# A change to a kernel

A Trainium2 kernel in raw Bass. Each change is traced through the code before it is run; then its result is given, and at the end why.

## The inputs

The reference program's inputs, by name, type and shape:

~~~text
L0_attn_x: float32 [16, 256, 128]
L0_attn_Wq: float32 [128, 128]
L0_attn_bq: float32 [128]
L0_attn_Wl: float32 [128, 32]
L0_attn_bl: float32 [32]
L0_attn_Wk: float32 [32, 128]
L0_attn_bk: float32 [128]
L0_attn_Wv: float32 [32, 128]
L0_attn_bv: float32 [128]
L0_attn_Wo: float32 [128, 128]
L0_attn_bo: float32 [128]
L0_ffn_Wqkv: float32 [6, 128, 3072]
L0_ffn_q_scale: float32 [6, 64]
L0_ffn_k_scale: float32 [6, 64]
L0_ffn_Wo: float32 [6, 1024, 128]
L0_ffn_ln_g: float32 [6, 128]
L0_ffn_ln_b: float32 [6, 128]
L0_ffn_W1: float32 [6, 128, 682]
L0_ffn_b1: float32 [6, 682]
L0_ffn_W2: float32 [6, 341, 128]
L0_ffn_b2: float32 [6, 128]
L1_attn_in_proj_w: float32 [644, 128]
L1_attn_conv_w: float32 [384, 4]
L1_attn_conv_b: float32 [384]
L1_attn_init_states: float32 [4, 64, 64]
L1_attn_dt_bias: float32 [4]
L1_attn_A_log: float32 [4]
L1_attn_D: float32 [4]
L1_attn_norm_w: float32 [256]
L1_attn_out_proj_w: float32 [128, 256]
L1_ffn_wqkv: float32 [2, 128, 1536]
L1_ffn_q_scale: float32 [2, 64]
L1_ffn_k_scale: float32 [2, 64]
L1_ffn_wo: float32 [2, 512, 128]
L1_ffn_ln_g: float32 [2, 128]
L1_ffn_ln_b: float32 [2, 128]
L1_ffn_w1: float32 [2, 128, 682]
L1_ffn_b1: float32 [2, 682]
L1_ffn_w2: float32 [2, 341, 128]
L1_ffn_b2: float32 [2, 128]
~~~

## The kernel

This version passes the check below. Parts that the changes do not touch are left out, as marked.

~~~python
from contextlib import ExitStack
import concourse.bass as bass
from concourse import mybir
ALU = mybir.AluOpType
ACT = mybir.ActivationFunctionType
F32 = mybir.dt.float32
BF16 = mybir.dt.bfloat16
I32 = mybir.dt.int32
AX_X = mybir.AxisListType.X
P = 128
NCH = 8
B, S = 2, 256
T = B * S // P
HD = 64
PAD = 64
BLK = 64
HID = 341
NF = 3
FS = [P, P, HID - 2 * P]
CHUNK = 512
# ... lines 21 to 23 left out
M_HEADS, M_INNER, M_STATE, M_TAPS = 4, 256, 64, 4
M_Z, M_X, M_B, M_C, M_DT = 0, 256, 512, 576, 640
AT_WO, AT_X1, AT_SHIFT, AT_TURN, AT_NORM, AT_BACK, AT_XN, AT_FF, AT_W2, AT_XI = 3, 4, 5, 6, 7, 8, 9, 10, 13, 14
def known(v, k):
    return isinstance(v, int) and v == k
def below(v, k):
    return isinstance(v, int) and v < k
class Stage:
    def __init__(self, sem, a, tag, heads, window, layers, pre):
        self.H, self.W, self.LAYERS = heads, window, layers
        self.NK = window + BLK
        self.NQ = heads * HD // CHUNK
        self.J = 4 * self.NQ
# ... lines 37 to 39 left out
        self.QK = 2 * self.NQ
        self.wqkv, self.wo, self.w1, self.w2 = a[pre + "wqkv"], a[pre + "wo"], a[pre + "w1"], a[pre + "w2"]
        self.vec, self.rows, self.rot, self.mask = a[tag + "_vec"], a[tag + "_rows"], a[tag + "_rot"], a[tag + "_mask"]
# ... lines 43 to 55 left out
        self.proj_full = sem(f"{tag}_proj_full")
        self.sq_ready = sem(f"{tag}_sq_ready")
        self.sum_ready = sem(f"{tag}_sum_ready")
        self.rotated = sem(f"{tag}_rotated")
# ... lines 60 to 63 left out
        self.v_stored = sem(f"{tag}_v_stored")
# ... lines 65 to 74 left out
        self.ln_turned = sem(f"{tag}_ln_turned")
        self.ln_ready = sem(f"{tag}_ln_ready")
        self.ln_back = sem(f"{tag}_ln_back")
        self.xn_stored = sem(f"{tag}_xn_stored")
        self.a_full = sem(f"{tag}_a_full")
        self.g_full = sem(f"{tag}_g_full")
        self.gelu_ready = sem(f"{tag}_gelu_ready")
        self.hid_ready = sem(f"{tag}_hid_ready")
# ... lines 83 to 153 left out
        self.dve_step = sem("s_dve_step")
# ... lines 155 to 164 left out
        self.before = self.n
# ... lines 166 to 169 left out
def build(nc, a, out):
    ctx = ExitStack()
    with ctx:
        def sb(name, shape, dt=F32):
            return ctx.enter_context(nc.sbuf_tensor(name, shape, dt))
        def sem(name):
            return ctx.enter_context(nc.semaphore(name))
        BS = B * S
# ... lines 178 to 186 left out
        hT = sb("hT", [P, B, PAD + S])
        fT = sb("fT", [P, B, 1 + S])
        xnT = sb("xnT", [P, B * S])
        xin = sb("xin", [P, T, P])
        ln_h = sb("ln_h", [P, T, P])
# ... lines 192 to 196 left out
        proj = [ctx.enter_context(nc.psum_tensor(f"proj{i}", [P, CHUNK], F32)) for i in range(2)]
        turn = [ctx.enter_context(nc.psum_tensor(f"turn{i}", [P, CHUNK], F32)) for i in range(2)]
        sc = [ctx.enter_context(nc.psum_tensor(f"sc{i}", [P, CHUNK], F32)) for i in range(2)]
        ops = ctx.enter_context(nc.psum_tensor("ops", [P, CHUNK], F32))
        acc = ctx.enter_context(nc.psum_tensor("acc", [P, CHUNK], F32))
        NP_ = 4
        prob = [sb(f"prob{i}", [P, CHUNK]) for i in range(NP_)]
        probT = [sb(f"probT{i}", [P, CHUNK]) for i in range(2)]
# ... lines 205 to 214 left out
        rcs = sb("rcs", [P, 8 * CHUNK])
# ... lines 216 to 228 left out
        wqkv = sb("wqkv", [P, 3 * 16 * HD])
        wo = sb("wo", [P, 8, P])
        w1 = sb("w1", [P, 2 * HID])
        w2 = sb("w2", [P, NF, P])
        vec = sb("vec", [P, 9])
# ... lines 234 to 236 left out
        maskf = sb("maskf", [P, 2, BLK + 64])
        mask = sb("mask", [P, 2, CHUNK], BF16)
        sq = [part((15 - i) * BS, [CHUNK]) for i in range(2)]
        rc = [rcs[:, i * CHUNK:(i + 1) * CHUNK] for i in range(4)]
        rs = [rcs[:, (4 + i) * CHUNK:(5 + i) * CHUNK] for i in range(4)]
# ... lines 242 to 247 left out
        hid = part(10 * BS, [NF, BS])
# ... lines 249 to 282 left out
        def tile_of(t):
            return t // 2, slice(PAD + P * (t % 2), PAD + P * (t % 2) + P)
# ... lines 285 to 291 left out
        def _(sp):
# ... lines 293 to 308 left out
            def layers(c, consts):
                sp.dma_start(rot[:], c.rot).then_inc(consts, 16)
                sp.dma_start(maskf[:, :, 0:c.NK], c.mask).then_inc(consts, 16)
                inner = c.H * HD
                def load_rows(L):
                    sp.dma_start(rows[:], c.rows[L].rearrange("(o n) -> o n", o=1).to_broadcast([P, 4 * HD])).then_inc(c.w_rows, 16)
                def load_qkv(L):
                    sp.dma_start(wqkv[:, 0:3 * inner], c.wqkv[L]).then_inc(c.w_qkv, 16)
                def load_o(L):
                    sp.dma_start(wo[:, 0:c.H // 2, :], c.wo[L].rearrange("(c p) n -> p c n", p=P)).then_inc(c.w_o, 16)
                def load_ff(L):
                    sp.dma_start(w1[:], c.w1[L]).then_inc(c.w_1, 16)
                    sp.dma_start(w2[:, 0:2, :], c.w2[L, 0:2 * P, :].rearrange("(c p) n -> p c n", p=P)).then_inc(c.w_2, 16)
                    sp.dma_start(w2[0:FS[2], 2, :], c.w2[L, 2 * P:HID, :]).then_inc(c.w_2, 16)
                def load_vec(L):
                    sp.dma_start(vec[:], c.vec[L]).then_inc(c.w_vec, 16)
                for load in (load_rows, load_qkv, load_o, load_ff, load_vec):
                    load(0)
                with sp.Fori(1, c.LAYERS) as L:
# ... lines 328 to 330 left out
                    sp.wait_ge(c.proj_full, n * (T * c.J))
# ... lines 332 to 347 left out
        def _(pool):
            link = Chain(pool, s.pool_step)
            pool.memset(hT[:], 0.0).then_inc(s.zeroed, 1)
            pool.memset(fT[:], 0.0).then_inc(s.zeroed, 1)
# ... lines 352 to 358 left out
            def layers(c, consts):
                per = T * 2 * c.NQ
                pool.wait_ge(consts, 32)
                with pool.Fori(0, c.LAYERS) as L:
                    pool.wait_ge(c.w_rows, L * 16 + 16)
                    tables(c)
                    with pool.Fori(0, NCH) as ch:
                        n = L * NCH + ch
                        link.enter(n, per)
                        for t in range(T):
                            for m in range(2 * c.NQ):
                                k = t * 2 * c.NQ + m
                                i = k % 4
                                pool.wait_ge(c.rotated, n * per + k + 1)
# ... lines 373 to 394 left out
        def _(act):
# ... lines 396 to 399 left out
            with act.Fori(0, NCH) as ch:
                act.wait_ge(s.e_back, ch * 2 + 1)
                copy(xnT[:], turn[1][:]).then_inc(s.e_out, 1)
                act.wait_ge(s.a_q_full, ch + 1)
                act.activation(a_q, proj[0][:], ACT.Identity, bias=a_b[:, 0:1]).then_inc(s.a_q_st, 1)
                act.wait_ge(s.a_l_full, ch + 1)
                act.activation(a_lat, proj[1][0:LATENT, :], ACT.Identity, bias=a_b[0:LATENT, 3:4]).then_inc(s.a_l_st, 1)
                act.wait_ge(s.a_k_full, ch + 1)
                act.activation(a_k, sc[0][:], ACT.Identity, bias=a_b[:, 1:2]).then_inc(s.a_k_st, 1)
# ... lines 409 to 412 left out
                def a_pT(n):
                    act.wait_ge(s.a_pt, ch * 32 + n + 1)
                    if n >= 2:
                        act.wait_ge(s.a_o_full, ch * 32 + n - 1)
                    copy(probT[n % 2][:], turn[n % 2][:]).then_inc(s.a_pT_st, 1)
                def a_oT(t):
                    act.wait_ge(s.a_ot, ch * 4 + t + 1)
                    copy(oT[:, 0, t * P:(t + 1) * P], proj[t % 2][:, 0:P]).then_inc(s.a_oT_st, 1)
                for n in range(T * AG + 1):
                    if n < T * AG:
                        a_exp(n)
                    if n >= 1:
                        a_pT(n - 1)
                    if n >= AG + 3 and (n - 3) % AG == 0:
                        a_oT((n - 3) // AG - 1)
                a_oT(T - 1)
            def layers(c, before):
                QK = c.QK
                def shift(n):
                    if not known(n, 0):
                        act.wait_ge(c.proj_full, n * (T * c.J))
                    copy(hT[64:P, :, PAD + 1:PAD + S],
# ... lines 435 to 451 stand in the diff
                    src = turn[j % 2][:].rearrange("p (r t) -> p r t", t=P)
                    dst = kT[:, 4 * bank:4 * bank + 4, b, cols] if j % 2 else qT[:, 4 * bank:4 * bank + 4, t * P:(t + 1) * P]
                    copy(dst, src).then_inc(c.qk_stored, 1)
                def exp(u, t, g):
                    act.wait_ge(c.s_less_max, u * c.G + g + 1)
                    p = prob[(t * c.G + g) % NP_][:, 0:GH * c.NK]
                    act.activation(p, p, ACT.Exp).then_inc(c.p_ready, 1)
                def pT_store(u, t, g):
                    k = t * c.G + g
                    act.wait_ge(c.p_turned, u * c.G + g + 1)
                    if not (known(u, 0) and g < 2):
                        act.wait_ge(c.o_full, u * c.G + g - 1)
                    copy(probT[k % 2][0:c.NK, :], turn[g % 2][0:c.NK, :]).then_inc(c.pT_stored, 1)
                def oT_store(u, t):
                    for i in range(c.NO):
                        act.wait_ge(c.o_turned, u * c.NO + i + 1)
                        copy(oT[:, 4 * i:4 * i + 4, t * P:(t + 1) * P],
                             turn[i % 2][:].rearrange("p (r t) -> p r t", t=P)).then_inc(c.oT_stored, 1)
                def feed_forward(m, at):
                    if at == AT_SHIFT:
                        act.wait_ge(c.x1_ready, m + 1)
                        copy(fT[64:P, :, 2:1 + S],
                             x1[64:P, :].rearrange("p (b t) -> p b t", b=B)[:, :, 0:S - 1]).then_inc(c.h_bot2, 1)
# ... lines 475 to 481 stand in the diff
                        if i >= 2:
                            act.wait_ge(c.hid_ready, m * NF + i - 1)
                        act.activation(gg[i % 2][0:FS[i], :], turn[0][0:FS[i], :], ACT.Gelu,
                                       bias=vec[0:FS[i], 6 + i:7 + i]).then_inc(c.gelu_ready, 1)
                def body(n, last=False):
                    first = known(n, 0)
                    for t in range(T):
                        u = n * T + t
# ... lines 490 to 506 stand in the diff
                            if st >= c.G and nxt:
                                for j in range(c.NQ):
                                    qk_store(u + 1, (t + 1) % T, (st - c.G) * c.NQ + j)
                            if t == T - 2 and st == c.G + 1 and not last:
                                shift(n + 1)
                            if not first:
                                feed_forward(n - 1, at)
                act.wait_ge(s.x_ready, before)
# ... lines 515 to 521 stand in the diff
                body(0)
                with act.Fori(1, c.N - 1) as n:
                    body(n)
                body(c.N - 1, last=True)
                oT_store(c.N * T - 1, T - 1)
                for at in range(AT_XI + 1):
                    feed_forward(c.N - 1, at)
            act.wait_ge(s.zeroed, 3)
            act.wait_ge(s.ones_set, 3)
            layers(lb, NCH)
            act.wait_ge(s.m_in, 96)
            act.wait_ge(s.m_zeroed, 1)
            link(act.activation(m_eA[:], m_rows[:, 1, :], ACT.Exp))
            with act.Fori(0, NCH) as ch:
                link.enter(ch, 1)
                act.wait_ge(s.e_back, 2 * NCH + 2 * ch + 1)
                copy(xnT[:], turn[1][:]).then_inc(s.e_out, 1)
                act.wait_ge(s.m_nv_st, ch + 1)
                link(act.activation(m_e[:], m_nv[:], ACT.Exp))
                act.activation(m_e[:], m_e[:], ACT.Ln, bias=1.0).then_inc(s.m_ln, 1)
                for j in range(4):
                    rows_ = P if j < 2 else M_STATE
                    act.wait_ge(s.m_proj, ch * 4 + j + 1)
                    copy(m_cin[0:rows_, j, :, XP:XP + S],
                         (proj[0], proj[1], sc[0], sc[1])[j][0:rows_, :].rearrange("p (b t) -> p b t", b=B)).then_inc(s.m_cin_st, 1)
                for i in range(2):
                    act.wait_ge(s.m_zfull, ch * 2 + i + 1)
                    act.activation(m_z[:, 2 * i:2 * i + 2, :], proj[i][:].rearrange("p (u n) -> p u n", u=2),
                                   ACT.Silu).then_inc(s.m_z_st, 1)
                for j in range(4):
                    rows_ = P if j < 2 else M_STATE
                    act.wait_ge(s.m_conv, ch * 4 + j + 1)
                    act.activation(m_xc[0:rows_, j, :], m_cv[0:rows_, j, :], ACT.Silu,
                                   bias=m_cw[0:rows_, j, M_TAPS:M_TAPS + 1]).then_inc(s.m_xc_st, 1)
                act.wait_ge(s.m_cumf, ch + 1)
                act.activation(m_ecum[:], acc[:, 64:64 + T * M_HEADS], ACT.Exp).then_inc(s.m_ecum_st, 1)
                for n in range(B * M_HEADS):
# ... lines 559 to 561 left out
                    act.activation(m_L[n % 2], turn[n % 2][:, 0:3 * P], ACT.Exp).then_inc(s.m_L_st, 1)
                for t in range(T):
                    act.wait_ge(s.m_g, ch * 4 + t + 1)
                    act.activation(m_off[:, t, :], m_y[:, t, :], ACT.Square, accum_out=m_ss[:, t:t + 1]).then_inc(s.m_ssr, 1)
                for i in range(2):
                    act.wait_ge(s.m_yt, ch * 2 + i + 1)
                    act.activation(m_yT[:, i, :], turn[i][:], ACT.Copy, scale=m_nw[:, i:i + 1]).then_inc(s.m_yT_st, 1)
                link.leave(NCH)
            layers(ld, 2 * NCH)
            with act.Fori(0, NCH) as ch:
                act.wait_ge(s.fin_t, ch + 1)
                copy(out_sb[:], turn[0][:].rearrange("p (t d) -> p t d", d=P)).then_inc(s.fin_st, 1)
                act.wait_ge(s.out_done, 16 * ch + 16)
        @block.vector
        def _(dve):
# ... lines 577 to 586 left out
            def layer_norm(src):
                for t in range(T):
                    last = dve.bn_stats(ln_st[:, t, :], src[:, t * P:(t + 1) * P])
                link(last)
                even, odd = ln_st[:, :, 1], ln_st[:, :, 4]
                dve.tensor_tensor(ln_mv[:, 0, :], even, odd, ALU.add)
                dve.tensor_tensor(ln_mv[:, 1, :], even, odd, ALU.subtract)
                link(dve.tensor_tensor(ln_mv[:, 2, :], ln_st[:, :, 2], ln_st[:, :, 5], ALU.add))
                dve.tensor_scalar(ln_mv[:, 3, :], ln_mv[:, 0, :], 0.5, None, ALU.mult)
                dve.scalar_tensor_tensor(ln_mv[:, 4, :], ln_mv[:, 1, :], 0.25, ln_mv[:, 1, :], ALU.mult, ALU.mult)
                link(dve.tensor_scalar(ln_mv[:, 5, :], ln_mv[:, 2, :], 1.0 / P, 1e-5, ALU.mult, ALU.add))
                link(dve.tensor_tensor(nw_s[:, 0:T], ln_mv[:, 4, :], ln_mv[:, 5, :], ALU.add))
                rsqrt(nw_y[:, 0:T], nw_s[:, 0:T], nw_t[:, 0:T])
                for t in range(T):
                    last = dve.tensor_scalar(ln_h[:, t, :], src[:, t * P:(t + 1) * P], ln_mv[:, 3, t:t + 1], nw_y[:, t:t + 1],
                                             ALU.subtract, ALU.mult)
                return last
# ... lines 604 to 606 left out
            def finish(ch, norm):
# ... lines 608 to 610 left out
                layer_norm(turn[0][:]).then_inc(s.e_ready, 1)
                dve.wait_ge(s.e_back, norm)
                link(dve.tensor_scalar(xi_of(ch), turn[1][:], 1.0, None, ALU.mult))
                dve.sem_inc(s.x_ready, 1)
            FINISH = LN_STEPS + 1
            with dve.Fori(0, NCH) as ch:
                link.enter(ch, LN_STEPS + 1 + T * (A_HEADS // 2) + T + 1 + FINISH)
                dve.wait_ge(s.x_in, ch * 16 + 16)
                layer_norm(xin[:].rearrange("p t d -> p (t d)")).then_inc(s.e_ready, 1)
                dve.wait_ge(s.e_turned, ch * 2 + 1)
                link(dve.tensor_copy(xT[:], turn[0][:]))
# ... lines 622 to 626 left out
                for t in range(T):
                    dve.wait_ge(s.a_v_full, ch * 4 + t + 1)
                    dve.tensor_tensor(a_v[:, t, :, 0:A_HD],
                                      acc[:, t * P:(t + 1) * P].rearrange("p (h d) -> p h d", d=A_HD),
# ... lines 631 to 657 left out
                dve.wait_ge(s.a_acc, ch + 1)
                link(dve.scalar_tensor_tensor(xT[:], acc[:], a_b[:, 2:3], xT[:], ALU.add, ALU.add))
                finish(ch, 2 * ch + 2)
                link.leave(NCH)
            def layers(c, consts):
                QK = 2 * c.NQ
                dve.wait_ge(consts, 32)
                for i in range(2):
                    link(dve.tensor_copy(mask[:, i, 0:GH * c.NK].rearrange("p (h k) -> p h k", h=GH),
                                         maskf[:, i:i + 1, 0:c.NK].to_broadcast([P, GH, c.NK])))
                per = T * (1 + RSQRT) + T * c.G * 2 + LN_STEPS + NF + 1 + 1
                def shift(n):
                    if not known(n, 0):
                        dve.wait_ge(c.proj_full, n * (T * c.J))
                    dve.tensor_scalar(hT[0:64, :, PAD:PAD + S],
                                      xi_of(n % NCH)[0:64, :].rearrange("p (b t) -> p b t", b=B),
                                      1.0, None, ALU.mult).then_inc(c.h_top, 1)
                def rotate(u, t, j):
                    k = t * QK + j
                    dve.wait_ge(c.sq_ready, u * QK + j + 1)
                    dve.tensor_reduce(ssq[:, 8 * j:8 * j + 8], sq[k % 2].rearrange("p (h d) -> p h d", d=HD),
# ... lines 679 to 685 stand in the diff
                    dve.tensor_tensor(rc[k % 4].rearrange("p (h r d) -> p h r d", r=2, d=HD // 2), q, tab[0], ALU.mult)
                    dve.tensor_tensor(rs[k % 4].rearrange("p (h r d) -> p h r d", r=2, d=HD // 2), q[:, :, ::-1, :],
                                      tab[1], ALU.mult).then_inc(c.rotated, 1)
                def inverse_norms(u, t, early):
                    w = 8 * QK
                    dve.wait_ge(c.sum_ready, (u + 1) * QK)
                    link(dve.tensor_scalar(nw_s[:, 0:w], ssq[:, 0:w], 1e-24, None, ALU.max))
                    if not early:
                        dve.wait_ge(c.roped, (u - 1) * QK)
                    rsqrt(inv[t % 2][:, 0:w], nw_s[:, 0:w], nw_t[:, 0:w])
                    dve.sem_inc(c.inv_ready, 1)
                def less_max(u, t, g):
                    k = t * c.G + g
                    v = sc[g % 2][:, 0:GH * c.NK].rearrange("p (h k) -> p h k", h=GH)
                    dve.wait_ge(c.s_full, u * c.G + g + 1)
                    if not (known(u, 0) and g < 2):
                        dve.wait_ge(c.s_less_max, u * c.G + g - 1)
                    link(dve.tensor_reduce(nmax[k % 2][:], v, AX_X, ALU.max, negate=True))
                    if not below(u * c.G + g, NP_):
                        dve.wait_ge(c.p_turned, u * c.G + g - NP_ + 1)
                    dve.tensor_tensor(prob[k % NP_][:, 0:GH * c.NK].rearrange("p (h k) -> p h k", h=GH), v,
                                      nmax[k % 2][:].rearrange("p (h o) -> p h o", o=1).to_broadcast([P, GH, c.NK]),
                                      ALU.add).then_inc(c.s_less_max, 1)
                def normalise(u, t, g, early):
                    k = t * c.G + g
                    v = ops[:, 0:GH * (HD + 1)].rearrange("p (h d) -> p h d", d=HD + 1)
                    dve.wait_ge(c.o_full, u * c.G + g + 1)
                    if not (known(u, 0) and g < 2):
                        dve.wait_ge(c.o_ready, u * c.G + g - 1)
                    link(dve.reciprocal(rden[k % 2][:, 0:GH], v[:, :, HD]))
                    if g == 0 and not early:
                        dve.wait_ge(c.o_turned, (u - 1) * c.NO)
                    dst = o_tok[t % 2][:, 0:c.H * HD].rearrange("p (w j r d) -> p w r j d", j=GH, r=2, d=HD)[:, g // 2, g % 2]
                    dve.tensor_tensor(dst, v[:, :, 0:HD],
                                      rden[k % 2][:, 0:GH].rearrange("p (h o) -> p h o", o=1).to_broadcast([P, GH, HD]),
                                      ALU.mult).then_inc(c.o_ready, 1)
                def feed_forward(m, at):
                    if at == AT_X1:
                        dve.wait_ge(c.wo_full, m + 1)
                        link(dve.tensor_tensor(x1[:], acc[:], xi_of(m % NCH), ALU.add))
                        dve.sem_inc(c.x1_ready, 1)
                        dve.tensor_scalar(fT[0:64, :, 1:1 + S], x1[0:64, :].rearrange("p (b t) -> p b t", b=B),
# ... lines 728 to 740 stand in the diff
                        dve.wait_ge(c.w2_full, m + 1)
                        link(dve.scalar_tensor_tensor(xi_of(m % NCH), acc[:], vec[:, 2:3], x1[:], ALU.add, ALU.add))
                        dve.sem_inc(c.xi_ready, 1)
                def body(n, last=False):
                    first = known(n, 0)
                    for t in range(T):
                        u = n * T + t
                        nxt = t + 1 < T or not last
                        if t == T - 1 and nxt:
                            dve.wait_ge(c.tables, (n + 1) // NCH + 1)
                        for st in range(c.G + 2):
                            at = t * (c.G + 2) + st
# ... lines 753 to 761 stand in the diff
                            if t == T - 2 and st == c.G + 1 and not last:
                                shift(n + 1)
                            if not first:
                                feed_forward(n - 1, at)
                shift(0)
                dve.wait_ge(c.tables, 1)
                for j in range(QK):
                    rotate(0, 0, j)
                inverse_norms(0, 0, True)
                body(0)
                with dve.Fori(1, c.N - 1) as n:
                    link.enter(n - 1, per)
                    body(n)
                    link.leave(c.N - 2)
                body(c.N - 1, last=True)
                for at in range(AT_XI + 1):
                    feed_forward(c.N - 1, at)
            layers(lb, s.lb_c)
            dve.wait_ge(s.m_in, 96)
            with dve.Fori(0, NCH) as ch:
                link.enter(ch, 1 + LN_STEPS + 6 + 4 * M_TAPS + 2 + B + 2 * B + 2 * B + 1 + RSQRT + 1 + FINISH)
# ... lines 783 to 785 left out
                layer_norm(turn[0][:]).then_inc(s.e_ready, 1)
# ... lines 787 to 789 left out
                link(dve.tensor_tensor(m_v[:].rearrange("p (t h) -> p t h", h=M_HEADS),
                                       acc[:, 0:T * M_HEADS].rearrange("p (t h) -> p t h", h=M_HEADS),
# ... lines 792 to 818 left out
                for b in range(B):
                    dve.wait_ge(s.m_cbf, ch * 2 + b + 1)
                    link(dve.tensor_tensor(m_cb[:, b, :], proj[b][:, 0:3 * P], upper[:], ALU.mult))
# ... lines 822 to 838 left out
                for b in range(B):
                    dve.wait_ge(s.m_yf, ch * 8 + M_HEADS * (b + 1))
                    y = m_y[:, 2 * b:2 * b + 2, :]
                    link(dve.tensor_tensor(y, (ops, acc)[b][:].rearrange("p (t n) -> p t n", t=2), y, ALU.add))
# ... lines 843 to 851 left out
                link(dve.tensor_tensor(xT[:], acc[:], xT[:], ALU.add))
# ... lines 853 to 862 left out
        def _(pe):
            def mm(o, l, r, start=True, stop=True):
                return pe.matmul(o, l, r, start=start, stop=stop, skip_group_check=True)
            def turn_tiles(dst, src):
                for t in range(T):
                    last = pe.transpose(dst[:, t * P:(t + 1) * P], src(t), ident[:])
                return last
            def finish(done):
                pe.wait_ge(s.xT_ready, done)
                turn_tiles(turn[0], lambda t: xT[:, t * P:(t + 1) * P]).then_inc(s.e_turned, 1)
                pe.wait_ge(s.e_ready, 2 * done)
                turn_tiles(turn[1], lambda t: ln_h[:, t, :]).then_inc(s.e_back, 1)
            pe.wait_ge(s.c_in, 64)
            pe.wait_ge(s.a_in, 112)
            with pe.Fori(0, NCH) as ch:
                pe.wait_ge(s.x_in, ch * 16 + 16)
                turn_tiles(turn[0], lambda t: xin[:, t, :]).then_inc(s.e_turned, 1)
                pe.wait_ge(s.e_ready, ch * 2 + 1)
                turn_tiles(turn[1], lambda t: ln_h[:, t, :]).then_inc(s.e_back, 1)
                pe.wait_ge(s.e_out, ch + 1)
                mm(proj[0][:], a_wq[:], xnT[:]).then_inc(s.a_q_full, 1)
                mm(proj[1][0:LATENT, :], a_wl[:], xnT[:]).then_inc(s.a_l_full, 1)
                pe.wait_ge(s.a_l_st, ch + 1)
                mm(sc[0][:], a_wk[:], a_lat).then_inc(s.a_k_full, 1)
                for t in range(T):
                    last = mm(acc[:, t * P:(t + 1) * P], a_lat[:, t * P:(t + 1) * P], a_wv[:])
# ... lines 889 to 891 left out
                def a_scores(n):
# ... lines 893 to 896 left out
                    for i in range(2):
                        last = mm(sc[n % 2][:, i * S:(i + 1) * S], a_qm[:, 2 * g + i, t * P:(t + 1) * P],
                                  a_k[:, (t // 2) * S:(t // 2 + 1) * S])
                    last.then_inc(s.a_s_full, 1)
                def a_turn(n):
# ... lines 902 to 904 left out
                    for i in range(4):
                        last = pe.transpose(turn[n % 2][:, i * P:(i + 1) * P], prob[n % NP_][:, i * P:(i + 1) * P], ident[:])
                    last.then_inc(s.a_pt, 1)
                def a_values(n):
# ... lines 909 to 914 left out
                    for i in range(2):
                        h = 2 * g + i
                        for u in range(2):
                            last = mm(ops[:, h * (A_HD + 1):(h + 1) * (A_HD + 1)],
# ... lines 919 to 921 left out
                def a_out_turn(t):
                    pe.wait_ge(s.a_o, ch * 4 + t + 1)
                    pe.transpose(proj[t % 2][:, 0:P], o_tok[t % 2][:, 0:P], ident[:]).then_inc(s.a_ot, 1)
                def a_out(t):
                    pe.wait_ge(s.a_oT_st, ch * 4 + t + 1)
                    return mm(acc[:, t * P:(t + 1) * P], a_wo[:], oT[:, 0, t * P:(t + 1) * P])
                for n in range(T * AG + 2):
                    if n < T * AG:
                        a_scores(n)
                    if 1 <= n <= T * AG:
                        a_turn(n - 1)
                    if n >= 2:
                        a_values(n - 2)
                    if n >= AG + 3 and (n - 3) % AG == 0:
                        a_out_turn((n - 3) // AG - 1)
                    if n >= AG + 5 and (n - 5) % AG == 0:
                        a_out((n - 5) // AG - 1)
                a_out_turn(T - 1)
                a_out(T - 1).then_inc(s.a_acc, 1)
                finish(ch + 1)
                pe.wait_ge(s.x_ready, ch + 1)
            def layers(c):
                QK = c.QK
                inner = c.H * HD
                turn_free = [None, None]
                def take_turn(i, sem_, value):
# ... lines 948 to 971 stand in the diff
                    for i in range(4):
                        last = pe.transpose(turn[j % 2][:, i * P:(i + 1) * P], rc[(t * QK + j) % 4][:, i * P:(i + 1) * P], ident[:])
                    last.then_inc(c.qk_turned, 1)
                def scores(u, t, g):
                    if not (known(u, 0) and g < 2):
                        pe.wait_ge(c.s_less_max, u * c.G + g - 1)
                    if g == 0:
                        pe.wait_ge(c.qk_stored, (u + 1) * QK)
                    mm(sc[g % 2][:, 0:GH * c.NK], identb[:], mask[:, t % 2, 0:GH * c.NK], stop=False)
                    b, cols = tile_of(t)
                    for j in range(GH):
                        h = head_of(g, j)
                        r = slice(HD * (h % 2), HD * (h % 2) + HD)
                        for blk in range(2):
                            first = cols.start + BLK * blk - c.W
                            last = mm(sc[g % 2][BLK * blk:BLK * (blk + 1), j * c.NK:(j + 1) * c.NK],
                                      qT[r, h // 2, t * P + BLK * blk:t * P + BLK * (blk + 1)],
                                      kT[r, h // 2, b, first:first + c.NK], start=False)
                    last.then_inc(c.s_full, 1)
                def turn_p(u, t, g):
                    pe.wait_ge(c.p_ready, u * c.G + g + 1)
                    take_turn(g % 2, c.pT_stored, u * c.G + g + 1)
                    for j in range(GH):
                        last = pe.transpose(turn[g % 2][0:c.NK, j * P:(j + 1) * P],
                                            prob[(t * c.G + g) % NP_][:, j * c.NK:(j + 1) * c.NK], ident[:])
                    last.then_inc(c.p_turned, 1)
                def values(u, t, g):
                    pe.wait_ge(c.pT_stored, u * c.G + g + 1)
                    if g == 0:
                        pe.wait_ge(c.v_stored, (u + 1) * QK)
                    if not (known(u, 0) and g == 0):
                        pe.wait_ge(c.o_ready, u * c.G + g)
                    for j in range(GH):
                        h = head_of(g, j)
                        for blk in range(2):
                            last = mm(ops[BLK * blk:BLK * (blk + 1), j * (HD + 1):(j + 1) * (HD + 1)],
                                      probT[(t * c.G + g) % 2][0:c.NK, j * P + BLK * blk:j * P + BLK * (blk + 1)],
                                      vb[t % 2][0:c.NK, blk, h, :])
                    last.then_inc(c.o_full, 1)
                def turn_o(u, t):
                    pe.wait_ge(c.o_ready, (u + 1) * c.G)
                    for i in range(c.NO):
                        take_turn(i % 2, c.oT_stored, u * c.NO + i + 1)
                        for r in range(4):
                            last = pe.transpose(turn[i % 2][:, r * P:(r + 1) * P],
                                                o_tok[t % 2][:, (4 * i + r) * P:(4 * i + r + 1) * P], ident[:])
                        last.then_inc(c.o_turned, 1)
                def feed_forward(m, at):
                    if at == AT_WO:
                        pe.wait_ge(c.oT_stored, (m + 1) * T * c.NO)
                        pe.wait_ge(c.w_o, (m // NCH) * 16 + 16)
                        if not known(m, 0):
                            pe.wait_ge(c.xi_ready, m)
                        for r in range(c.H // 2):
                            last = mm(acc[:], wo[:, r, :], oT[:, r, :], start=(r == 0), stop=(r == c.H // 2 - 1))
                        last.then_inc(c.wo_full, 1)
# ... lines 1028 to 1051 stand in the diff
                    first = known(n, 0)
                    turn_free[0], turn_free[1] = (c.qk_stored, n * (T * QK) + QK - 1), (c.qk_stored, n * (T * QK) + QK)
                    for t in range(T):
                        u = n * T + t
                        nxt = t + 1 < T or not last
                        if t == T - 1 and nxt:
                            pe.wait_ge(c.w_qkv, ((n + 1) // NCH) * 16 + 16)
                            pe.wait_ge(c.h_top, n + 2)
                            pe.wait_ge(c.h_bot, n + 2)
                        for st in range(c.G + 2):
# ... lines 1062 to 1073 stand in the diff
                                    turn_qk(u + 1, (t + 1) % T, (st - c.G) * c.NQ + j)
                            if st >= 2:
                                values(u, t, st - 2)
                            if not first:
                                feed_forward(n - 1, at)
# ... lines 1079 to 1086 stand in the diff
                with pe.Fori(1, c.N - 1) as n:
                    body(n)
                body(c.N - 1, last=True)
                turn_o(c.N * T - 1, T - 1)
                for at in range(AT_XI + 1):
                    feed_forward(c.N - 1, at)
            pe.wait_ge(s.identb_ready, 1)
            layers(lb)
            pe.wait_ge(s.m_in, 96)
            with pe.Fori(0, NCH) as ch:
                pe.wait_ge(s.m_x, ch + 1)
                turn_tiles(turn[0], lambda t: xT[:, t * P:(t + 1) * P]).then_inc(s.e_turned, 1)
                pe.wait_ge(s.e_ready, 2 * NCH + 2 * ch + 1)
                turn_tiles(turn[1], lambda t: ln_h[:, t, :]).then_inc(s.e_back, 1)
                pe.wait_ge(s.e_out, NCH + ch + 1)
                for t in range(T):
                    last = mm(acc[:, t * M_HEADS:(t + 1) * M_HEADS], xnT[:, t * P:(t + 1) * P], m_win[:, M_DT:M_DT + M_HEADS])
                last.then_inc(s.m_dtf, 1)
                for bank, lo, n in ((proj[0], M_X, P), (proj[1], M_X + P, P), (sc[0], M_B, M_STATE), (sc[1], M_C, M_STATE)):
                    mm(bank[0:n, :], m_win[:, lo:lo + n], xnT[:]).then_inc(s.m_proj, 1)
                for i in range(2):
                    pe.wait_ge(s.m_cin_st, ch * 4 + i + 1)
                    for u in range(2):
                        t = 2 * i + u
                        last = mm(proj[i][:, u * M_INNER:(u + 1) * M_INNER], xnT[:, t * P:(t + 1) * P], m_win[:, M_Z:M_Z + M_INNER])
# ... lines 1112 to 1114 left out
                for t in range(T):
                    av = [m_a[:, u * M_HEADS:(u + 1) * M_HEADS] for u in range(T)]
                    o = acc[:, 64 + t * M_HEADS:64 + (t + 1) * M_HEADS]
                    if t % 2:
                        mm(o, ONE, av[t - 1], stop=False)
                    last = mm(o, U, av[t], start=(t % 2 == 0))
                last.then_inc(s.m_cumf, 1)
                def segments(n):
# ... lines 1123 to 1127 left out
                    o = turn[n % 2]
                    mm(o[:, 0:P], am[0], U)
                    mm(o[:, P:2 * P], am[1], U)
                    mm(o[:, 2 * P:3 * P], am[0], ONE, stop=False)
                    mm(o[:, 2 * P:3 * P], m_ab[:, b * M_HEADS + h, :], U, start=False).then_inc(s.m_df, 1)
# ... lines 1133 to 1146 left out
                for b in range(B):
                    for i, (ku, qu) in enumerate(((0, 0), (1, 1), (0, 1))):
                        last = mm(proj[b][:, i * P:(i + 1) * P], m_xc[0:M_STATE, 2, (2 * b + ku) * P:(2 * b + ku + 1) * P],
                                  m_xc[0:M_STATE, 3, (2 * b + qu) * P:(2 * b + qu + 1) * P])
                    last.then_inc(s.m_cbf, 1)
                for b in range(B):
                    pe.wait_ge(s.m_xdt_st, ch * 2 + b + 1)
                    for u in range(2):
                        last = mm(sc[b][:, u * M_INNER:(u + 1) * M_INNER], m_xc[0:M_STATE, 3, (2 * b + u) * P:(2 * b + u + 1) * P],
# ... lines 1156 to 1158 left out
                for n in range(B * M_HEADS):
# ... lines 1160 to 1163 left out
                    y = (ops, acc)[b]
                    M = m_M[n % 2]
                    xh = [m_xdt[:, 2 * b + u, h * HD:(h + 1) * HD] for u in range(2)]
                    mm(y[:, h * HD:(h + 1) * HD], M[:, 0:P], xh[0])
                    mm(y[:, M_INNER + h * HD:M_INNER + (h + 1) * HD], M[:, 2 * P:3 * P], xh[0], stop=False)
                    mm(y[:, M_INNER + h * HD:M_INNER + (h + 1) * HD], M[:, P:2 * P], xh[1], start=False).then_inc(s.m_yf, 1)
                pe.wait_ge(s.m_L_st, ch * 8 + B * M_HEADS)
                pe.wait_ge(s.m_yn, ch * 4 + T)
                for j in range(2):
                    for t in range(T):
                        last = pe.transpose(turn[j][:, t * P:(t + 1) * P], m_y[:, t, j * P:(j + 1) * P], ident[:])
                    last.then_inc(s.m_yt, 1)
                for j in range(2):
                    pe.wait_ge(s.m_yT_st, ch * 2 + j + 1)
                    last = mm(acc[:], m_wout[:, j, :], m_yT[:, j, :], start=(j == 0), stop=(j == 1))
# ... lines 1179 to 1181 left out
            with pe.Fori(0, NCH) as ch:
                pe.wait_ge(s.fin_x, ch + 1)
                turn_tiles(turn[0], lambda t: xT[:, t * P:(t + 1) * P]).then_inc(s.fin_t, 1)
                pe.wait_ge(s.fin_st, ch + 1)
def _rotary(np, window, n, head):
# ... lines 1187 to 1191 left out
    scale = base[None, :] ** ((np.arange(n, dtype=f) - n // 2) / f(window // 2))[:, None]
    scale = np.concatenate([scale, scale], -1)
    sign = np.concatenate([-np.ones(head // 2, f), np.ones(head // 2, f)])[None, :]
    cos, sin = np.cos(freq), np.sin(freq) * sign
    t = np.concatenate([cos * scale * f(8.0), sin * scale * f(8.0), cos / scale, sin / scale], -1).astype(f)
    return np.ascontiguousarray(t.reshape(n // 128, 128, 4 * head).transpose(1, 0, 2))
def _masks(np, window):
# ... lines 1199 to 1201 left out
    first = band | ((j < 0) & (np.arange(128)[:, None] < 64))
    return np.ascontiguousarray(np.stack([np.where(first, -1e30, 0.0), np.where(band, -1e30, 0.0)], 1).astype(np.float32))
def kernel(**inputs):
# ... lines 1205 to 1214 left out
    cols = np.zeros((128, 4), f)
    for i, n in enumerate(("bq", "bk", "bo")):
        cols[:, i] = inputs["L0_attn_" + n]
    cols[0:32, 3] = inputs["L0_attn_bl"]
    put("a_cols", cols)
# ... lines 1220 to 1225 left out
    for tag, pre, ins, names, window, heads in (
            ("lb", "L0f_", "L0_ffn_", ("Wqkv", "Wo", "W1", "W2"), 32, 16),
            ("ld", "L1f_", "L1_ffn_", ("wqkv", "wo", "w1", "w2"), 64, 8)):
        for n, m in zip(("wqkv", "wo", "w1", "w2"), names):
# ... lines 1230 to 1251 left out
    w, bias = np.asarray(inputs["L1_attn_conv_w"]), np.asarray(inputs["L1_attn_conv_b"])
    for j, (lo, n) in enumerate(((0, 128), (128, 128), (256, 64), (320, 64))):
        cw[0:n, j, 0:4] = w[lo:lo + n]
        cw[0:n, j, 4] = bias[lo:lo + n]
# ... lines 1256 to 1265 left out
~~~

## The check

Each version is built for the chip and then run in the instruction-level simulator with its race detector on. The run must end, and the outputs must be finite and agree with the reference within bounds. A version can fail by a data race, a semaphore race, a deadlock, NaN or inf, wrong values, a read of memory that it has not written, or a refusal by the build. The simulator fills memory that was never written with NaN and refuses most reads of bytes that still belong to an earlier tile.

## Change 1, to the kernel above

~~~diff
--- before.py
+++ after.py
@@ -435,17 +435,17 @@
                          xi_of(n % NCH)[64:P, :].rearrange("p (b t) -> p b t", b=B)[:, :, 0:S - 1]).then_inc(c.h_bot, 1)
                 def squares(u, t, j):
                     k = t * QK + j
-                    act.wait_ge(c.proj_full, u * c.J + j + 1)
+                    act.wait_ge(c.proj_full, u * c.J + 2 * j + 1)
                     if not (known(u, 0) and j < 2):
                         act.wait_ge(c.sum_ready, u * QK + j - 1)
-                    act.activation(sq[k % 2], proj[j % 2][:], ACT.Square).then_inc(c.sq_ready, 1)
+                    act.activation(sq[k % 2], proj[0][:], ACT.Square).then_inc(c.sq_ready, 1)
                 def v_store(u, t, j, early):
-                    act.wait_ge(c.proj_full, u * c.J + QK + j + 1)
+                    act.wait_ge(c.proj_full, u * c.J + 2 * j + 2)
                     if not early:
                         act.wait_ge(c.o_full, (u - 1) * c.G)
                     blk, bank = j // c.NQ, j % c.NQ
                     copy(vb[t % 2][0:c.NK, blk, 8 * bank:8 * bank + 8, 0:HD],
-                         proj[j % 2][0:c.NK, :].rearrange("p (h d) -> p h d", d=HD)).then_inc(c.v_stored, 1)
+                         proj[1][0:c.NK, :].rearrange("p (h d) -> p h d", d=HD)).then_inc(c.v_stored, 1)
                 def qk_store(u, t, j):
                     act.wait_ge(c.qk_turned, u * QK + j + 1)
                     bank, b, cols = j // 2, t // 2, tile_of(t)[1]
@@ -475,7 +475,7 @@
                     if at == AT_XN:
                         act.wait_ge(c.w_vec, (m // NCH) * 16 + 16)
                         act.wait_ge(c.ln_back, m + 1)
-                        act.activation(xnT[:], turn[1][:], ACT.Identity, bias=vec[:, 1:2], scale=vec[:, 0:1]).then_inc(c.xn_stored, 1)
+                        act.activation(xnT[:], acc[:], ACT.Identity, bias=vec[:, 1:2], scale=vec[:, 0:1]).then_inc(c.xn_stored, 1)
                     if AT_FF <= at < AT_FF + NF:
                         i = at - AT_FF
                         act.wait_ge(c.g_full, m * NF + i + 1)
@@ -490,17 +490,14 @@
                         nxt = t + 1 < T or not last
                         for st in range(c.G + 2):
                             at = t * (c.G + 2) + st
-                            if nxt:
-                                for j in range(2 * st, min(2 * st + 2, c.J)):
-                                    if j < QK:
-                                        squares(u + 1, (t + 1) % T, j)
-                                    else:
-                                        v_store(u + 1, (t + 1) % T, j - QK, first and t == 0)
+                            if nxt and st < QK:
+                                squares(u + 1, (t + 1) % T, st)
+                                v_store(u + 1, (t + 1) % T, st, first and t == 0)
                             if st < c.G:
                                 exp(u, t, st)
                             if 1 <= st <= c.G:
                                 pT_store(u, t, st - 1)
-                            if st == 1 and not (first and t == 0):
+                            if st == 2 and not (first and t == 0):
                                 if t == 1 and not first:
                                     act.wait_ge(c.wo_full, n)
                                 oT_store(u - 1, (t - 1) % T)
@@ -515,7 +512,6 @@
                 shift(0)
                 for j in range(QK):
                     squares(0, 0, j)
-                for j in range(QK):
                     v_store(0, 0, j, True)
                 for j in range(QK):
                     qk_store(0, 0, j)
@@ -679,7 +675,7 @@
                                       AX_X, ALU.add).then_inc(c.sum_ready, 1)
                     if not known(u, 0) and (QK == 4 or not known(u, 1)):
                         dve.wait_ge(c.qk_turned, u * QK + j - 3)
-                    q = proj[j % 2][:].rearrange("p (h r d) -> p h r d", r=2, d=HD // 2)
+                    q = proj[0][:].rearrange("p (h r d) -> p h r d", r=2, d=HD // 2)
                     kind = 2 * HD * (j % 2)
                     tab = [rots[:, t % 2:t % 2 + 1, kind + i * HD:kind + (i + 1) * HD].rearrange("p o (r d) -> p o r d", r=2)
                            .to_broadcast([P, 8, 2, HD // 2]) for i in range(2)]
@@ -728,13 +724,13 @@
                                           1.0, None, ALU.mult).then_inc(c.h_top2, 1)
                     if at == AT_NORM:
                         dve.wait_ge(c.ln_turned, m + 1)
-                        layer_norm(turn[0][:]).then_inc(c.ln_ready, 1)
+                        layer_norm(acc[:]).then_inc(c.ln_ready, 1)
                     if AT_FF <= at < AT_FF + NF:
                         i = at - AT_FF
                         dve.wait_ge(c.w_vec, (m // NCH) * 16 + 16)
                         dve.wait_ge(c.a_full, m * NF + i + 1)
                         dve.wait_ge(c.gelu_ready, m * NF + i + 1)
-                        link(dve.scalar_tensor_tensor(hid[0:FS[i], i, :], turn[1][0:FS[i], :], vec[0:FS[i], 3 + i:4 + i],
+                        link(dve.scalar_tensor_tensor(hid[0:FS[i], i, :], acc[0:FS[i], :], vec[0:FS[i], 3 + i:4 + i],
                                                       gg[i % 2][0:FS[i], :], ALU.add, ALU.mult))
                         dve.sem_inc(c.hid_ready, 1)
                     if at == AT_XI:
@@ -753,9 +749,9 @@
                             if st < c.G:
                                 less_max(u, t, st)
                             if nxt:
-                                for j in range(2 * st, min(2 * st + 2, QK)):
-                                    rotate(u + 1, (t + 1) % T, j)
-                                if st == c.NQ - 1:
+                                if st < QK:
+                                    rotate(u + 1, (t + 1) % T, st)
+                                if st == QK - 1:
                                     inverse_norms(u + 1, (t + 1) % T, first and t == 0)
                             if st >= 2:
                                 normalise(u, t, st - 2, first and t < 2)
@@ -948,24 +944,20 @@
                     if turn_free[i] is not None:
                         pe.wait_ge(*turn_free[i])
                     turn_free[i] = (sem_, value)
-                def project(u, t, j):
-                    if j >= 2:
-                        i = j - 2
-                        if i < QK:
-                            pe.wait_ge(c.rotated, u * QK + i + 1)
-                        else:
-                            pe.wait_ge(c.v_stored, u * QK + i - QK + 1)
-                    elif not known(u, 0):
-                        pe.wait_ge(c.v_stored, u * QK + j - 1)
+                def project_qk(u, t, j):
+                    if not (known(u, 0) and j == 0):
+                        pe.wait_ge(c.rotated, u * QK + j)
                     b, cols = tile_of(t)
-                    if j < QK:
-                        o = (j % 2) * inner + (j // 2) * CHUNK
-                        mm(proj[j % 2][:], hT[:, b, cols], wqkv[:, o:o + CHUNK]).then_inc(c.proj_full, 1)
-                    else:
-                        blk, bank = (j - QK) // c.NQ, (j - QK) % c.NQ
-                        first = cols.start + BLK * blk - c.W
-                        o = 2 * inner + bank * CHUNK
-                        mm(proj[j % 2][0:c.NK, :], hT[:, b, first:first + c.NK], wqkv[:, o:o + CHUNK]).then_inc(c.proj_full, 1)
+                    o = (j % 2) * inner + (j // 2) * CHUNK
+                    mm(proj[0][:], hT[:, b, cols], wqkv[:, o:o + CHUNK]).then_inc(c.proj_full, 1)
+                def project_v(u, t, j):
+                    if not (known(u, 0) and j == 0):
+                        pe.wait_ge(c.v_stored, u * QK + j)
+                    b, cols = tile_of(t)
+                    blk, bank = j // c.NQ, j % c.NQ
+                    first = cols.start + BLK * blk - c.W
+                    o = 2 * inner + bank * CHUNK
+                    mm(proj[1][0:c.NK, :], hT[:, b, first:first + c.NK], wqkv[:, o:o + CHUNK]).then_inc(c.proj_full, 1)
                 def turn_qk(u, t, j):
                     pe.wait_ge(c.roped, u * QK + j + 1)
                     take_turn(j % 2, c.qk_stored, u * QK + j + 1)
@@ -1028,24 +1020,23 @@
                     if at == AT_TURN:
                         pe.wait_ge(c.h_top2, m + 1)
                         pe.wait_ge(c.h_bot2, m + 1)
-                        take_turn(0, c.ln_ready, m + 1)
-                        turn_tiles(turn[0], lambda t: fT[:, t // 2, 1 + P * (t % 2):1 + P * (t % 2) + P]).then_inc(c.ln_turned, 1)
+                        turn_tiles(acc, lambda t: fT[:, t // 2, 1 + P * (t % 2):1 + P * (t % 2) + P]).then_inc(c.ln_turned, 1)
                     if at == AT_BACK:
                         pe.wait_ge(c.ln_ready, m + 1)
-                        take_turn(1, c.xn_stored, m + 1)
-                        turn_tiles(turn[1], lambda t: ln_h[:, t, :]).then_inc(c.ln_back, 1)
+                        turn_tiles(acc, lambda t: ln_h[:, t, :]).then_inc(c.ln_back, 1)
                     if AT_FF <= at < AT_FF + NF:
                         i = at - AT_FF
                         pe.wait_ge(c.w_1, (m // NCH) * 16 + 16)
                         pe.wait_ge(c.xn_stored, m + 1)
                         take_turn(0, c.gelu_ready, m * NF + i + 1)
                         mm(turn[0][0:FS[i], :], w1[:, HID + i * P:HID + i * P + FS[i]], xnT[:]).then_inc(c.g_full, 1)
-                        take_turn(1, c.hid_ready, m * NF + i + 1)
-                        mm(turn[1][0:FS[i], :], w1[:, i * P:i * P + FS[i]], xnT[:]).then_inc(c.a_full, 1)
+                        if i > 0:
+                            pe.wait_ge(c.hid_ready, m * NF + i)
+                        mm(acc[0:FS[i], :], w1[:, i * P:i * P + FS[i]], xnT[:]).then_inc(c.a_full, 1)
                     if at == AT_W2:
                         pe.wait_ge(c.w_2, (m // NCH) * 32 + 32)
+                        pe.wait_ge(c.hid_ready, m * NF + NF)
                         for i in range(NF):
-                            pe.wait_ge(c.hid_ready, m * NF + i + 1)
                             last = mm(acc[:], w2[0:FS[i], i, :], hid[0:FS[i], i, :], start=(i == 0), stop=(i == NF - 1))
                         last.then_inc(c.w2_full, 1)
                 def body(n, last=False):
@@ -1062,12 +1053,12 @@
                             at = t * (c.G + 2) + st
                             if st < c.G:
                                 scores(u, t, st)
-                            if nxt:
-                                for j in range(2 * st, min(2 * st + 2, c.J)):
-                                    project(u + 1, (t + 1) % T, j)
+                            if nxt and st < QK:
+                                project_qk(u + 1, (t + 1) % T, st)
+                                project_v(u + 1, (t + 1) % T, st)
                             if 1 <= st <= c.G:
                                 turn_p(u, t, st - 1)
-                            if st == 1 and not (first and t == 0):
+                            if st == 2 and not (first and t == 0):
                                 turn_o(u - 1, (t - 1) % T)
                             if st >= c.G and nxt:
                                 for j in range(c.NQ):
@@ -1079,8 +1070,9 @@
                 pe.wait_ge(c.w_qkv, 16)
                 pe.wait_ge(c.h_top, 1)
                 pe.wait_ge(c.h_bot, 1)
-                for j in range(c.J):
-                    project(0, 0, j)
+                for j in range(QK):
+                    project_qk(0, 0, j)
+                    project_v(0, 0, j)
                 for j in range(QK):
                     turn_qk(0, 0, j)
                 body(0)
~~~

### Trace

1. Hunks, in order.
 - ACT `squares` and `v_store`: new `proj_full` values, and fixed banks `proj[0]` for q/k and `proj[1]` for v.
 - ACT AT_XN reads `acc` instead of `turn[1]`.
 - ACT body: one square and one v store per stage while `st < QK`. `oT_store` moves from stage 1 to stage 2.
 - ACT prologue interleaves the two.
 - DVE `rotate` reads `proj[0]`.
 - DVE layer norm and `hid` read `acc`.
 - DVE body: one rotate per stage, with `inverse_norms` at `st == QK - 1`.
 - PE `project` splits into `project_qk` (waits `rotated`) and `project_v` (waits `v_stored`).
 - PE AT_TURN, AT_BACK and the `a` matmul write `acc` without `take_turn`. W2 takes one `hid_ready` wait up front.
 - PE body and prologue follow, with `turn_o` at stage 2.

2. Sizes. lb has 16 heads: NQ=2, QK=4, J=8. ld has 8 heads: NQ=1, QK=2, J=4. `normalise` places 4 heads per group; with GH=4, G is 4 and 2, so a tile has 6 or 4 stages. The definitions of G and NO are left out; their uses fit G=4, NO=2 and G=2, NO=1.

3. Do the `proj_full` counts match? PE issues qk0, v0, qk1, v1 and so on, so qk j completes as count u*J+2j+1 and v j as u*J+2j+2. For lb at u=0 the values are 1,2 / 3,4 / 5,6 / 7,8. For u=5, j=3 they are 47 and 48. ld at u=1 has 5,6 / 7,8. These equal the ACT waits. The total per tile is still J, so `n * (T * c.J)` in `shift` and SP keeps its meaning. The Trainium skill's tensor page has matmuls completing in program order.

4. Is `proj[0]` free at each write? `project_qk(u,t,j)` waits `rotated >= u*QK + j`, which is the rotate of the preceding qk, including the previous tile's last when j=0. That rotate waited `sq_ready`, and its last read of the bank carries the `rotated` increment, so both ACT's and DVE's reads have ended. u=0, j=0 has no predecessor inside the layer. PE gets there only after `h_top` and `h_bot`, which follow the previous phase. Closed.

5. Is `proj[1]` free? `project_v` waits `v_stored >= u*QK + j`, again the preceding store: u=0, j=3 waits 3 and u=1, j=0 waits 4. Rows 0:NK are written and the same rows read. QK stores are made per tile (2 blocks × NQ), so `values` waiting `(u+1)*QK` is right.

6. Can the per-stage schedule deadlock? At stage 3 of a middle lb tile, PE `project_qk(u+1,3)` needs rotate 2. DVE does that at stage 2 after `less_max(2)`, whose scores PE issued at the head of stage 2. Rotate 2 needs square 2, which heads ACT's stage 2 and needs only `proj_full` and `sum_ready` of square 0. `v_store(u+1,0)` now waits `o_full >= u*G` at stage 0. PE's last values of tile u-1 come at stage G+1 of the preceding tile, already issued, and their `pT_stored` comes from ACT stage G. No cycle. In the prologue PE waits `rotated >= 1` before qk1. ACT does square 0, v 0, square 1, and DVE rotates as squares arrive.

7. Does later `inverse_norms` starve `turn_qk`? lb does it at stage 3 after rotate 3, and PE first needs `roped` at stage 4. ld does it at stage 1, needed at stage 2. DVE's `rotate(u+1,3)` waits `qk_turned >= 4(u+1)`, tile u's turns, issued a tile earlier. The wait `roped >= u*QK` is for the previous tile. `ssq` is read at stage QK-1 under `link`, before the next tile's reduces. The number of linked instructions per body does not change, so `per` holds. Most of Pool's body is left out, but its `rotated` count order is untouched.

8. Turn banks at stage 2. PE does `turn_p(1)` into turn[1], then `turn_o`: i=0 into turn[0] after `pT_stored` of g=0, i=1 into turn[1] after `pT_stored` of g=1. ACT stage 2 stores pT 1 and then oT, so both waits are met. For ld `turn_qk` j=0 follows in the same stage and takes turn[0] after `oT_stored`; ACT's order is pT, oT, qk, which matches. The body ends with `turn_qk` as the last user of both banks (lb j=2,3; ld j=0,1). That fits the preset `QK - 1` and `QK`.

9. WO at `at`=3 needs all oT of layer-chunk m. `turn_o` of its last tile is at t=0, stage 2, one stage ahead for both lb and ld. oT tile 0 of the next chunk is stored at t=1 after `wo_full >= n`; PE issued WO at 3, before `at` 8 (lb) or 6 (ld). Closed.

10. The `acc` chain, m-th pass.
 - WO writes after `xi_ready >= m`.
 - DVE reads it for x1, then increments `h_top2`. AT_TURN waits `h_top2 >= m+1`, so the read has ended.
 - DVE layer norm waits `ln_turned`, and its last `acc` read carries `ln_ready`. AT_BACK waits that.
 - ACT reads after `ln_back` and increments `xn_stored`. The first `a` matmul waits it.
 - `a` i=1 waits `hid_ready >= 3m+1`, i=2 waits 3m+2, W2 waits 3m+3.
 
 Every rewrite is behind the last reader, including the quieter case i=0, where `xn_stored` is the guard.

11. Stale accumulation bits in `acc`? The `a` matmuls use start=True, and so does W2 at i=0. By the Trainium skill's PSUM page, that clears the bank's bits on the quadrants written. W2 writes all 128 partitions, so an 85-row `a` result cannot leak in. DVE's `hid` takes one PSUM input (`acc`) and one SBUF input (`gg`), which is legal.

12. turn[0] now passes from turn_qk, turn_o or the preceding `g` directly to `g`, whose `take_turn` waits that user. At lb stage 10 (t=1, st=4) ACT does `qk_store` before its feed-forward, so the wait clears. turn[1] no longer carries feed-forward data. Mamba reuses it after oT or pT stores that PE has already waited for.

13. hT reuse: `shift(n+1)` at t=T-2, stage G+1 waits all T*J projections. The last are issued at stage QK-1 (3 or 1), earlier than G+1 (5 or 3). PE takes the new hT only after `h_top` and `h_bot` at t=T-1.

14. No fault follows from the printed lines. The riskiest new access is the chain of transposes and `a` matmuls in `acc` between WO and W2. It is closed by `h_top2`, `ln_ready`, `xn_stored`, the `hid_ready` waits before `a` i=1 and i=2, and `pe.wait_ge(c.hid_ready, m * NF + NF)`. The forecast is a pass, with a remainder of doubt for the left-out Pool and SP lines.

Verdict before the run: it passes the check (chance of passing: 88 in 100).

### Result

The version passed the check.

## Why change 1 passed

A near version failed with a data race:

~~~text
PsumBankConflict: PSUM bank conflict (core 0): PE WRITE(acc) and the earlier DVE READ(acc) both use PSUM bank 7, partitions 0-31, and nothing orders them: the earlier instruction is DVE instruction #1489 and engine PE is only synchronized with DVE instructions through #1488.
[cut]
~~~

From that version to this one:

~~~diff
--- before.py
+++ after.py
@@ -1036,6 +1036,6 @@
                     if at == AT_W2:
                         pe.wait_ge(c.w_2, (m // NCH) * 32 + 32)
+                        pe.wait_ge(c.hid_ready, m * NF + NF)
                         for i in range(NF):
-                            pe.wait_ge(c.hid_ready, m * NF + i + 1)
                             last = mm(acc[:], w2[0:FS[i], i, :], hid[0:FS[i], i, :], start=(i == 0), stop=(i == NF - 1))
                         last.then_inc(c.w2_full, 1)
~~~

The change puts the transposes, layer-norm input and `a` products between WO and W2 into `acc`. The weakest point is the last handover. DVE reads `acc` to form `hid` for i=2, and W2's first matmul, `start=(i == 0)`, then overwrites the bank.

The `a` matmul for i=2 waits only for `hid_ready` 3m+2, so it covers the reads for i=0 and i=1. For m=0, the near version's first W2 matmul waits for 1, which was already reached. Nothing there covers the i=2 read. The passing line `pe.wait_ge(c.hid_ready, m * NF + NF)` waits for 3 before any write. DVE increments only after `link(dve.scalar_tensor_tensor(... acc[0:FS[i], :] ...))`.

The message gives PE WRITE(acc) against DVE READ(acc) in bank 7, with PE synchronized through #1488 but not #1489. It does not name the source lines; likely the pair is W2's i=0 matmul and an i=2 `hid` read, since moving this wait is the only difference.

In the kernel before the change, `a` stood in `turn[1]`. The per-i waits then protected only `hid`, and `acc` had no `hid` reader. The rule comes from the message and from the Trainium skill's PSUM page: two engines' accesses to one bank and quadrant must be ordered. The simulator's pass proves nothing about a chip, and no chip run is shown.

The trace in hindsight. The forecast was right. Step 10 decided it: "`a` i=1 waits `hid_ready >= 3m+1`, i=2 waits 3m+2, W2 waits 3m+3", the last being exactly the wait whose late placement failed in the near version. Step 2 assumed GH=4, G and NO, whose definitions are left out, and step 7 passed over most of Pool's body. The pass settles the doubt about the left-out Pool and SP lines for the simulator only.

To carry over. When an intermediate product moves into the PSUM bank that a later accumulation uses, check that the accumulation's first matmul waits for the last reader of the intermediate, and not only for the first slice of its SBUF operand.
